# A change to a kernel

A Trainium2 kernel in raw Bass. Each change is traced through the code before it is run; then its result is given, and at the end why.

## The inputs

The reference program's inputs, by name, type and shape:

~~~text
x: float32 [12500, 128]
src: int32 [212500]
dst: int32 [212500]
edge_type_9: int32 [212500]
L0_gnn_W_msg: float32 [128, 128]
L0_gnn_b_msg: float32 [128]
L0_gnn_edge_embed: float32 [9, 128]
L0_gnn_W_ih: float32 [384, 128]
L0_gnn_W_hh: float32 [384, 128]
L0_gnn_b_ih: float32 [384]
L0_gnn_b_hh: float32 [384]
L1_gnn_eps: float32 []
L1_gnn_W1: float32 [128, 128]
L1_gnn_b1: float32 [128]
L1_gnn_gamma: float32 [128]
L1_gnn_beta: float32 [128]
L1_gnn_W2: float32 [128, 128]
L1_gnn_b2: float32 [128]
~~~

## The kernel

This version passes the check below. Parts that the changes do not touch are left out, as marked.

~~~python
from contextlib import ExitStack
import concourse.bass as bass
from concourse import mybir
N, F, E, TYPES = 12500, 128, 212500, 9
P = 128
BLOCKS = -(-N // P)
NPAD = BLOCKS * P
COLS = 1664
EPAD = COLS * P
TILES = EPAD // P
TPP = TILES // P
STEPS = E // P + BLOCKS
# ... lines 13 to 17 left out
GPC = CH // G
# ... lines 19 to 28 left out
RSLOTS = 4
BODIES = CHUNKS // RSLOTS
# ... lines 31 to 33 left out
SW = SB * P
RW = 136
PIECES, HALVES = 3, 2
TROWS = HALVES * PIECES * TYPES
KEY = F
FAR = 255.0
NBK = BLOCKS + 1
PADNODE = BLOCKS * P
LNG = 7
LNW = LNG * P
LN_TURNS = BLOCKS // LNG
NBUF = 4
NHI, NLO = 13, 8
DCOLS = 8
DPIECE = P
DPIECES = COLS // DPIECE
DROWS, DW = DCOLS * NHI, DCOLS * NLO
DIG_AT = 3
NG = 2
GW = NG * P
TURNS = BLOCKS // NG
ACT_BLOCKS = 46
VG = 4
VGROUPS = (BLOCKS - ACT_BLOCKS) // VG
FIN = 7
WIDE = 4 * P
# ... lines 60 to 67 stand in the diff
SCHUNKS = [-(-(n + BLOCKS) // CH) for n in PASSES]
FIRST_C = [sum(SCHUNKS[:z]) for z in range(NPASS)]
TILES_BY = [sum(PASSES[:z + 1]) for z in range(NPASS)]
# ... lines 71 to 78 stand in the diff
SS = -(-SUMS // P)
ROWS_D = SUMS * P
def pick_phases():
    turns = TURNS // 2
    plan, at = [(0, 1, None, 0, 0), (1, turns, None, 0, 0), (turns, turns + 1, None, 0, 0)], turns + 1
    for z in range(NPASS - 1):
        a = -(-(-(-(TILES_BY[z] + BLOCKS) // CH)) // 2)
        assert at <= a
        plan.append((at, a, None, 0, 0))
        s, n, rate = FIRST_C[z], SCHUNKS[z], SUM_RATE[z]
        plan.append((a, a + 1, s, rate, rate))
        full = n // rate
        plan.append((a + 1, a + full, s + rate, rate, rate))
        at = a + full
        if n % rate:
            plan.append((at, at + 1, s + full * rate, n % rate, rate))
            at += 1
    assert at <= PAIRS
    plan.append((at, PAIRS, None, 0, 0))
    return [p for p in plan if p[1] > p[0]]
PICK_PHASES = pick_phases()
D_OWN = NPASS * DW
D_BLK = D_OWN + NPASS * NLO
D_COL = D_BLK + NPASS * DROWS
# ... lines 103 to 107 left out
for _name, _width in (("ident", P), ("ones", P), ("before", P), ("iota", P), ("iota_p", 1), ("thr", NBK), ("node", NBK),
                      ("blk", NBK), ("step", SS), ("done", SS), ("lneps", 1), ("bneps", 1), ("pad", RW),
# ... lines 110 to 112 left out
def build_gnn(nc, x, edges, dst_next, weights, bias_cols, embed, b_msg, b2, eps1, consts, out):
    f32, i32, bf16 = mybir.dt.float32, mybir.dt.int32, mybir.dt.bfloat16
    ALU, ACT, AX = mybir.AluOpType, mybir.ActivationFunctionType, mybir.AxisListType
    ds = bass.ds
    ctx = ExitStack()
    with ctx:
# ... lines 119 to 123 left out
        def S(name):
            if name not in held:
                held[name] = ctx.enter_context(nc.semaphore(name))
            return held[name]
        def wait(engine, name, value):
            if not isinstance(value, int) or value > 0:
# ... lines 130 to 132 left out
        table_d = nc.dram_tensor("msg_table", (NPAD + 1, F), f32).ap()
# ... lines 134 to 136 left out
        sumrow_d = nc.dram_tensor("sum_block_offsets", (SS * P,), i32).ap()
        loc_d = nc.dram_tensor("step_targets", (SW, P), bf16).ap()
        rows_d = nc.dram_tensor("rows_by_src", (ROWS_D, RW), f32).ap()
        x1_d = nc.dram_tensor("x_after_layer0", (NPAD, F), f32).ap()
        H = sb("H", [P, NPAD])
        Y = sb("Y", [P, NPAD + (G - 1) * P])
# ... lines 143 to 173 left out
        lastrow = rowtab[64:65, GROUPS + TGROUPS:GROUPS + TGROUPS + 2 * NPASS * BLOCKS].rearrange("p (a b) -> p a b", a=2)
        base_s = sb("base_s", [P, NPASS, NBK])
# ... lines 176 to 185 left out
        viol = H[:, 0:COLS]
        tile_lt = viol[:, 0:NBK * TPP].rearrange("p (b t) -> p b t", t=TPP)
        blktmp = Y[:, 7 * COLS:7 * COLS + 1024].bitcast(bf16)[:, 0:SB * (BLOCKS - 1)] \
            .rearrange("p (s b) -> p s b", s=SB)
        fld = [Y[:, k * SW:(k + 1) * SW] for k in range(7)]
        fldi = [v.bitcast(i32) for v in fld]
# ... lines 192 to 196 left out
        digits = ranked[:, :, :].rearrange("p a c -> p (a c)")
# ... lines 198 to 200 left out
        skeys = [stepE[:, 2 * CH * RW + k * G * P:2 * CH * RW + (k + 1) * G * P] for k in range(2)] \
            + [digits[:, 0:G * P], blk1hf.bitcast(f32)[:, 0:G * P]]
# ... lines 203 to 225 left out
        step_at, bstep_s, part_s, boff_s = small(SS), small(SS), small(SS), small(SS, i32)
# ... lines 227 to 237 left out
        mvn = small(BLOCKS * 2)
        sdn, rstdn, nbn = small(BLOCKS), small(BLOCKS), small(BLOCKS)
        fin_mv = small(2)
        lastf = small(BLOCKS)
# ... lines 242 to 246 left out
        def bank(k):
            return ps[:, k, :]
# ... lines 249 to 281 left out
        def sum_loop(engine, body):
            with engine.Fori(0, FBODIES) as j:
                for r in range(RSLOTS):
                    body(j * RSLOTS, j, r)
            for r in range(FCH - FBODIES * RSLOTS):
                body(FBODIES * RSLOTS, FBODIES, r)
# ... lines 288 to 294 left out
        def rows_used(r):
            return 16 * len(range(r, OV, 2)) if r < 2 else 0
# ... lines 297 to 313 left out
        def _(sp):
# ... lines 315 to 318 left out
            def load_x(i):
                sp.dma_start(xbuf[i % NBUF].rearrange("p (b f) -> p b f", f=F), xv[:, i * LNG:(i + 1) * LNG, :]) \
# ... lines 321 to 331 left out
            sp.dma_start(bmsgb, b_msg.rearrange("(a f) -> a f", a=1).to_broadcast([TROWS, F])).then_inc(S("w_in"), 16)
            sp.dma_start(b2b[:, :], b2.rearrange("(a f) -> a f", a=1).to_broadcast([P, F])).then_inc(S("w_in"), 16)
# ... lines 334 to 339 left out
            sp.dma_start(table_d[NPAD:NPAD + 1, :], const("pad")[0:1, 0:F]).then_inc(S("tab_pad"), 16)
# ... lines 341 to 352 left out
            for i in range(LN_TURNS):
# ... lines 354 to 358 left out
                if i == 2:
                    sp.wait_ge(S("packed_ready"), 1)
                    sp.dma_start(fldi[1][:, 0:TILES].rearrange("p (a e) -> p a e", e=P),
# ... lines 362 to 364 left out
                sp.dma_start(table_d[0:NPAD, :].rearrange("(b p) f -> p b f", p=P)[:, i * LNG:(i + 1) * LNG, :],
                             tabt[i % NBUF].rearrange("p (b f) -> p b f", f=F)).then_inc(S(f"tab_out{i % NBUF}"), 16)
            sp.wait_ge(S("loc_ready"), 1)
            sp.dma_start(loc_d.rearrange("(s p) e -> p s e", p=P),
                         fld[1].bitcast(bf16)[:, 0:SW].rearrange("p (s e) -> p s e", e=P)).then_inc(S("loc_out"), 16)
            sp.wait_ge(S("lastrow_set"), 1)
            fixed = 0
            for z in range(NPASS):
                for c in range(USED[z] // CH, SCHUNKS[z]):
                    q = max(0, USED[z] - c * CH)
                    sp.dma_start(rows_d.rearrange("(c p k) w -> c p k w", p=P, k=CH)[FIRST_C[z] + c][:, q:CH, :],
                                 const("pad").unsqueeze(1).to_broadcast([P, CH - q, RW])).then_inc(S("pads_out"), 16)
# ... lines 377 to 386 left out
            def relay(j, r):
# ... lines 388 to 390 left out
                if not isinstance(m, int) or m >= LEAD:
# ... lines 392 to 395 left out
            padded = NPASS * BLOCKS
# ... lines 397 to 416 left out
            def cell_in(i, k):
                sp.dma_start(cell_x[k].rearrange("p (b f) -> p b f", f=F), xv[:, ds(i * NG, NG), :]) \
                    .then_inc(S(f"cell_x{k}"), 16)
            def x1_out(i):
                x1v = x1_d.rearrange("(b p) f -> p b f", p=P)
                sp.wait_ge(S("x1_kept"), i + 1)
                sp.dma_start(x1v[:, ds(i * NG, NG), :], H[:, ds(i * GW, GW)].rearrange("p (b f) -> p b f", f=F)) \
# ... lines 424 to 455 left out
            loc_in(1, 1)
            def feed(j, k, sums, first, own):
                c = j * 2 + k
                if first in FIRST_C:
                    z = FIRST_C.index(first)
                    landed(z)
                    for s, h in ((first, first % 2), (first + 1, 1 - first % 2)):
                        wait(sp, "sum_done", (s - 1) * GPC)
                        srows_in(s, h)
                if not (isinstance(c, int) and c + 2 >= CHUNKS):
                    sp.wait_ge(S("pick_oh"), (c + 1) * GPC)
                    loc_in(c + 2, k)
                for s, h in sums:
                    after = [FIRST_C[z + 1] for z in range(NPASS - 1) if isinstance(s, int) and s < FIRST_C[z + 1]]
                    if not (isinstance(s, int) and s + 2 >= after[0]):
                        sp.wait_ge(S("sum_done"), (s + 1) * GPC)
                        srows_in(s + 2, h)
            pick_loop(sp, feed)
            sp.wait_ge(S("picked"), GROUPS)
            landed(NPASS - 1)
            def rows_in(c, r):
                sp.dma_start(rrows[r].rearrange("p a w -> p (a w)"), rows_v[ds(c + OV, 1), :, :].rearrange("a p w -> (a p) w")) \
                    .then_inc(S(f"rows_in{r}"), 16)
# ... lines 479 to 487 stand in the diff
            fin_in(0)
            def next_rows(j):
                for r in range(RSLOTS):
                    sp.wait_ge(S("sum_done"), ((j - 1) * RSLOTS + r + 3) * GPC + OV * GPC)
                    rows_in(j * RSLOTS + r, r)
            with sp.Fori(1, FBODIES - 1) as j:
                next_rows(j)
                fin_in(j)
            next_rows(FBODIES - 1)
            fin_in(FBODIES - 1, BLOCKS - (FBODIES - 1) * RSLOTS * XB)
            for r in range(FCH - FBODIES * RSLOTS):
                sp.wait_ge(S("sum_done"), ((FBODIES - 1) * RSLOTS + r + 3) * GPC + OV * GPC)
                rows_in(FBODIES * RSLOTS + r, r)
            for i in range(FIN):
                sp.wait_ge(S("out_ready"), -(-((i + 1) * FINW) // WIDE))
                sp.dma_start(ov[:, i * (BLOCKS // FIN):(i + 1) * (BLOCKS // FIN), :],
                             H[:, i * FINW:(i + 1) * FINW].rearrange("p (b f) -> p b f", f=F)).then_inc(S("out_done"), 16)
            sp.wait_ge(S("out_done"), FIN * 16)
        @block.gpsimd
        def _(pool):
            pool.wait_ge(S("flag_set"), 1)
            unsorted = pool.value_load(flag[0:1, 0:1], min_val=0, max_val=1)
            with pool.If(unsorted == 0):
                pool.wait_ge(S("packed_out"), 16)
            with pool.If(unsorted != 0):
                with pool.Fori(0, COLS // G) as n:
                    pool.wait_ge(S("sort_pos"), n + 1)
                    plain(pool)
                    for q in range(G):
                        pool.indirect_dma_start(
                            out=packed_d.rearrange("a (b c) -> (a b) c", c=1),
                            out_offset=bass.IndirectOffsetOnAxis(ap=possl[:, q:q + 1], axis=0),
# ... lines 520 to 524 left out
            for s in range(SB):
                pool.indirect_dma_start(out=fldi[0][:, s * P:(s + 1) * P], out_offset=None, in_=packed_d[:, :],
                                        in_offset=bass.IndirectOffsetOnAxis(ap=tile_i[:, s:s + 1], axis=0)) \
# ... lines 528 to 539 left out
            def gather(b, h):
                pool.wait_ge(S("idx_ready"), b + 1)
                for g in range(BGROUPS):
# ... lines 543 to 546 left out
                    for q in range(G):
                        pool.indirect_dma_start(out=ring[:, r * G + q, 0:F], out_offset=None, in_=table_d[:, :],
                                                in_offset=bass.IndirectOffsetOnAxis(
                                                    ap=idxslot[:, h, g * G + q:g * G + q + 1], axis=0)) \
                            .then_inc(S(f"ring_dma{r}"), 16)
                    if g == BGROUPS // 2 and not (isinstance(b, int) and b == BATCHES - 1):
# ... lines 553 to 564 left out
            def scatter(b, h):
                pool.wait_ge(S("idx_ready"), BATCHES + b + 1)
                for g in range(BGROUPS):
# ... lines 568 to 570 left out
                    for q in range(G):
                        pool.indirect_dma_start(
                            out=rows_d[:, :], out_offset=bass.IndirectOffsetOnAxis(
                                ap=idxslot[:, h, g * G + q:g * G + q + 1], axis=0),
                            in_=ring[:, r * G + q, :], in_offset=None).then_inc(S(f"ring_dma{r}"), 16)
                    if g == BGROUPS // 2 and not (isinstance(b, int) and b == BATCHES - 1):
                        place_idx(b + 1, 1 - h, posE)
            pool.wait_ge(S("pads_out"), 16 * sum(SCHUNKS[z] - USED[z] // CH for z in range(NPASS)) + NPASS * BLOCKS * 32)
# ... lines 579 to 581 left out
            def key_onehots(c0, j, r):
                k = r % 2
                pool.wait_ge(S(f"rows_in{r}"), j * 16 + 16 + rows_used(r))
                pool.wait_ge(S("sum_done"), (c0 + r + 1 + OV) * GPC)
# ... lines 586 to 591 left out
        def _(act):
# ... lines 593 to 604 left out
            def keep_hT(i):
# ... lines 606 to 608 left out
                nc.scalar.copy(H[:, a:a + 512], bank(2 * k))
                nc.scalar.copy(H[:, a + 512:a + LNW], bank(2 * k + 1)[:, 0:LNW - 512]).then_inc(S("hT_ready"), 1)
# ... lines 611 to 636 left out
            def zero_y(a, b):
                m = (b - a) // 512 * 512
                nc.scalar.copy(Y[:, a:a + m].rearrange("p (a b) -> p a b", b=512),
                               zeros_b[:, :].unsqueeze(1).to_broadcast([P, m // 512, 512]))
# ... lines 641 to 705 left out
            def norm1(b):
                return nc.scalar.activation(H[:, ds(b * P, P)], H[:, ds(b * P, P)], ACT.Relu,
# ... lines 708 to 713 left out
            def move_rows(j, r):
# ... lines 715 to 717 left out
                nc.scalar.copy(ring[:, r * G:(r + 1) * G, KEY:KEY + 1], skeyE[:, ds(m * G, G)].unsqueeze(2))
                act.wait_ge(S("picked"), last)
                nc.scalar.copy(ring[:, r * G:(r + 1) * G, 0:F],
                               bank(r % GPC).rearrange("p (q f) -> p q f", f=F)).then_inc(S("row_moved"), 1)
# ... lines 722 to 731 left out
            def key_onehots(c0, j, r):
                k = r % 2
                act.wait_ge(S(f"rows_in{r}"), j * 16 + 16 + rows_used(r))
                act.wait_ge(S("sum_done"), (c0 + r + 1 + OV) * GPC)
# ... lines 736 to 741 left out
                for g in range(GPC):
                    act.wait_ge(S("bank_free"), (c0 + r + OV) * GPC + g + 1)
# ... lines 744 to 760 left out
        def _(dve):
            vs = nc.vector
            seq = [0]
            def link(ins):
                seq[0] += 1
                ins.then_inc(S("dve_seq"), 1)
                dve.wait_ge(S("dve_seq"), seq[0])
# ... lines 768 to 789 left out
            def digit_onehots(i):
                wait(dve, "hist_ps", i - 1)
                a = i * DPIECE
                vs.tensor_tensor(hi_oh[i % 2].rearrange("p (c h) -> p c h", h=NHI),
                                 hi_b[:, a:a + DPIECE].unsqueeze(2).to_broadcast([P, DPIECE, NHI]),
                                 iota_b[:, 0:NHI].unsqueeze(1).to_broadcast([P, DPIECE, NHI]), ALU.is_equal)
                vs.tensor_tensor(lo_oh[i % 2].rearrange("p (c h) -> p c h", h=NLO),
                                 lo_b[:, a:a + DPIECE].unsqueeze(2).to_broadcast([P, DPIECE, NLO]),
                                 iota_b[:, 0:NLO].unsqueeze(1).to_broadcast([P, DPIECE, NLO]), ALU.is_equal) \
# ... lines 799 to 802 left out
            link(vs.tensor_copy(before_b[:, :], const("before")))
# ... lines 804 to 807 left out
            vs.tensor_reduce(vcol, viol, axis=AX.X, op=ALU.add).then_inc(S("viol_summed"), 1)
            link(vs.tensor_copy(tile_end, raw_dst[:, P - 1:COLS:P]))
            dve.wait_ge(S("viol_summed"), 1)
            link(vs.tensor_tensor(tile_lt, tile_end.unsqueeze(1).to_broadcast([P, NBK, TPP]),
                                  const("node").unsqueeze(2).to_broadcast([P, NBK, TPP]), ALU.is_lt))
            vs.tensor_reduce(part_d, tile_lt, axis=AX.X, op=ALU.add).then_inc(S("tiles_counted"), 1)
# ... lines 814 to 829 left out
            with dve.If(unsorted != 0):
# ... lines 831 to 846 left out
                with dve.Fori(0, COLS // G) as n:
                    vs.tensor_tensor(sort_1h, dblk[:, ds(n * G, G)].unsqueeze(1).to_broadcast([P, NBK, G]),
                                     const("blk").unsqueeze(2).to_broadcast([P, NBK, G]), ALU.is_equal).then_inc(S("sort_oh"), 1)
# ... lines 850 to 852 left out
                    vs.tensor_reduce(possl, sort_mul.rearrange("p b q -> p q b"), axis=AX.X, op=ALU.add)
# ... lines 854 to 856 left out
            def step_blocks(first, bstep, tmp):
                link(vs.tensor_tensor(tmp, const("step")[:, 0:SB].unsqueeze(2).to_broadcast([P, SB, BLOCKS - 1]),
                                      first[:, 1:BLOCKS].unsqueeze(1).to_broadcast([P, SB, BLOCKS - 1]), ALU.is_ge))
                link(vs.tensor_reduce(bstep, tmp, axis=AX.X, op=ALU.add))
            vs.memset(bank(6)[:, 0:NPASS * DW], 0.0)
# ... lines 862 to 872 left out
            link(vs.tensor_tensor(tile_cmp, part_d[:, 1:BLOCKS].unsqueeze(1).to_broadcast([P, G, BLOCKS - 1]),
                                  tile_thr.unsqueeze(2).to_broadcast([P, G, BLOCKS - 1]), ALU.is_lt))
            link(vs.tensor_reduce(tiles_at, tile_cmp, axis=AX.X, op=ALU.add))
# ... lines 876 to 899 left out
            def digit_fields():
                dve.wait_ge(S("packed_in"), 16)
                link(vs.tensor_scalar(packed, fldi[1][:, 0:TILES], 28, None, ALU.logical_shift_right))
                link(vs.tensor_copy(hi_b, packed))
                link(vs.tensor_scalar(packed, fldi[1][:, 0:TILES], 25, NLO - 1, ALU.logical_shift_right, ALU.bitwise_and))
# ... lines 905 to 916 left out
            link(vs.tensor_tensor(digits[0:DROWS, 0:NPASS * DW].rearrange("p (z w) -> p z w", w=DW),
                                  bank(6)[0:DROWS, 0:NPASS * DW].rearrange("p (z w) -> p z w", w=DW),
                                  const("diag")[0:DROWS, :].unsqueeze(1).to_broadcast([DROWS, NPASS, DW]), ALU.mult))
            nc.vector.sem_inc(S("hist_read"), 1)
            LOC, SRC, VAL = fld[4], fld[3], fld[5]
            v3 = lambda a: a.rearrange("p (s e) -> p s e", e=P)
            dve.wait_ge(S("packed_in"), 16)
            link(vs.tensor_scalar(fldi[2][:, 0:TILES], fldi[1][:, 0:TILES], 18, None, ALU.logical_shift_right))
            vs.tensor_copy(SRC[:, 0:TILES], fldi[2][:, 0:TILES]).then_inc(S("field"), 1)
            dve.wait_ge(S("field"), 1)
            dve.wait_ge(S("step_tiles_in"), SB * 16)
            own = digits[0:DROWS, D_OWN:D_OWN + NPASS * NLO].rearrange("p (z l) -> p z l", l=NLO)
            link(vs.tensor_reduce(own, digits[0:DROWS, 0:NPASS * DW].rearrange("p (z j l) -> p z l j", l=NLO, z=NPASS),
                                  axis=AX.X, op=ALU.add))
            vs.tensor_tensor(digits[0:DROWS, D_BLK:D_BLK + NPASS * DROWS].rearrange("p (z h l) -> p z h l", l=NLO, z=NPASS),
                             own.unsqueeze(2).to_broadcast([DROWS, NPASS, NHI, NLO]),
                             const("own_hi")[0:DROWS, :].unsqueeze(1).unsqueeze(3).to_broadcast([DROWS, NPASS, NHI, NLO]),
                             ALU.mult).then_inc(S("src_digits"), 1)
            dve.wait_ge(S("fields_moved"), 4)
            dve.wait_ge(S("src_col"), 1)
            vs.tensor_copy(digits[0:DROWS, D_COL:D_COL + NPASS], bank(7)[0:DROWS, 512 - NPASS:512]).then_inc(S("src_counted"), 1)
            link(vs.tensor_scalar(fldi[1], fldi[0], 4, 16383, ALU.logical_shift_right, ALU.bitwise_and))
            link(vs.tensor_tensor(v3(LOC), v3(fldi[1]), boff_f.unsqueeze(2).to_broadcast([P, SB, P]), ALU.subtract))
            link(vs.tensor_scalar(VAL, LOC, 0.0, None, ALU.is_ge))
            link(vs.scalar_tensor_tensor(out=VAL, in0=LOC, scalar=float(P), in1=VAL, op0=ALU.is_lt, op1=ALU.mult))
            link(vs.scalar_tensor_tensor(out=LOC, in0=LOC, scalar=-FAR, in1=VAL, op0=ALU.add, op1=ALU.mult))
            link(vs.tensor_scalar(LOC, LOC, FAR, None, ALU.add))
            vs.tensor_copy(lastf[:, 3:4], LOC[:, 0:1]).then_inc(S("field"), 1)
# ... lines 945 to 954 stand in the diff
                                  const("blk").unsqueeze(1).to_broadcast([P, NPASS, NBK]), ALU.add))
            for z in range(NPASS):
                m = vs.tensor_scalar(base_s[:, z, :], firsts3[:, z, :], float(FIRST_C[z] * CH), float(P), ALU.add, ALU.mult)
            m.then_inc(S("base_s"), 1)
            link(vs.tensor_scalar(fldi[3], fldi[0], 15, None, ALU.bitwise_and))
            vs.tensor_copy(VAL, fldi[3]).then_inc(S("field"), 1)
            lastv = lastrow
            for z in range(NPASS):
                last = firsts3[64:65, z, 1:NBK]
                vs.tensor_scalar(lastv[:, 0, z * BLOCKS:(z + 1) * BLOCKS], last, float(FIRST_C[z] * CH - 1), None, ALU.add)
                link(vs.tensor_scalar(lastv[:, 1, z * BLOCKS:(z + 1) * BLOCKS], last, float(FIRST_C[z] * CH - 2), 0.0,
                                      ALU.add, ALU.max))
            dve.wait_ge(S("starts_ps_s"), 1)
            low = digits[64:65, 0:2 * NPASS * BLOCKS].bitcast(i32).rearrange("p (a b) -> p a b", a=2)
            link(vs.tensor_scalar(low, lastv, CH - 1, None, ALU.bitwise_and))
            link(vs.tensor_scalar(lastv, lastv, 4, 11, ALU.logical_shift_right, ALU.logical_shift_left))
            link(vs.tensor_tensor(lastv, lastv, low, ALU.bitwise_or))
            tmp = fldi[2][:, 0:TILES]
            vs.memset(sblkE[:, TILES:TILES + G], 0.0)
            link(vs.tensor_scalar(tmp, srcI, 7, None, ALU.logical_shift_right))
            link(vs.tensor_copy(sblkE[:, 0:TILES], tmp))
            link(vs.tensor_scalar(tmp, srcI, P - 1, None, ALU.bitwise_and))
            link(vs.tensor_copy(skeyE[:, :], tmp))
            nc.vector.sem_inc(S("fields_read"), 1)
            def step_onehots(c, k):
                wait(dve, "agg_done", (c - 1) * GPC)
                vs.tensor_tensor(type_slots(k), typE[:, ds(c * CH, CH)].unsqueeze(2).unsqueeze(3).to_broadcast([P, CH, PIECES, TYPES]),
                                 iota_ps[:, 0:TYPES].unsqueeze(1).unsqueeze(1).to_broadcast([P, CH, PIECES, TYPES]),
                                 ALU.is_equal)
                vs.tensor_tensor(oh[:, k, :, :], locE[:, ds(c * CH, CH)].unsqueeze(2).to_broadcast([P, CH, P]),
                                 iota_ps.unsqueeze(1).to_broadcast([P, CH, P]), ALU.is_equal).then_inc(S("oh_ready"), 1)
            def block_onehots(n, slot):
                wait(dve, "rank_counted", n - 3)
                vs.tensor_tensor(own_blocks(slot), sblkE[:, ds(n * G, G)].unsqueeze(2).to_broadcast([P, G, NBK]),
                                 blk_ps.unsqueeze(1).to_broadcast([P, G, NBK]), ALU.is_equal).then_inc(S("blk_made"), 1)
            def block_sums(n, slot):
                dve.wait_ge(S("blk_made"), n + 1)
                vs.tensor_reduce(blks[:, slot, :], own_blocks(slot).rearrange("p q b -> p b q"), axis=AX.X, op=ALU.add) \
# ... lines 993 to 995 left out
            def group_offsets(c, row=steprow, regs=regs):
                vs.load(regs, row[0:1, ds(c * CH, CH)].rearrange("p (g q) -> p g q", q=G)[:, :, 0])
                return [dve.snap(r, min_val=0, max_val=(BLOCKS - 1) * P) for r in regs]
            def layer0(j, k, ranks=True):
                c = j * 2 + k
                offs = group_offsets(c)
                for g in range(GPC):
                    n = c * GPC + g
                    if ranks:
                        dve.wait_ge(S("rank_ps"), n + 1)
                        own_ranks = ranked[:, g % 2, :].rearrange("p (q b) -> p q b", q=G)
                        vs.tensor_tensor(own_ranks, rank_ps.unsqueeze(1).to_broadcast([P, G, NBK]), own_blocks(g), ALU.mult) \
# ... lines 1008 to 1010 left out
                        vs.tensor_reduce(posE[:, ds(n * G, G)], own_ranks, axis=AX.X, op=ALU.add)
                        block_sums(n + 1, (g + 1) % G)
                    if g == 2 and not (isinstance(c, int) and c == CHUNKS - 1):
                        step_onehots(c + 1, 1 - k)
                    if isinstance(n, int) and n == 0:
                        dve.wait_ge(S("y_zero"), 1)
                    dve.wait_ge(S("agg_done"), n + 1)
                    wait(dve, "agg_added", n)
                    yb = Y[:, ds(offs[g], 512)]
                    vs.tensor_tensor(yb, yb, bank(1 + g), ALU.add).then_inc(S("agg_added"), 1)
            dve.wait_ge(S("steprow_in"), 64)
            dve.wait_ge(S("fields_moved"), 12)
            for k in range(NBUF):
                dve.wait_ge(S(f"tab_out{k}"), len(range(k, LN_TURNS, NBUF)) * 16)
            vs.tensor_copy(iota_ps, iota_f)
            vs.memset(ring[:, :, F:RW], 0.0).then_inc(S("ring_tails"), 1)
            link(vs.tensor_copy(blk_ps, const("blk")))
            step_onehots(0, 0)
            block_onehots(0, 0)
            block_sums(0, 0)
            nc.vector.sem_inc(S("lastrow_set"), 1)
            for k in range(2):
                layer0(0, k)
            with dve.Fori(1, TCHUNKS // 2) as j:
# ... lines 1035 to 1047 stand in the diff
                pos, own = posE[:, q:TILES:G], sblkE[:, q:TILES:G]
                ta, tb = digits[:, 0:TGROUPS].bitcast(i32), blk1hf[:, 0:2 * TGROUPS].bitcast(i32)
                for a in range(q):
                    link(vs.tensor_tensor(ta, own, sblkE[:, a:TILES:G], ALU.is_equal))
                    link(vs.tensor_tensor(pos, pos, ta, ALU.add))
                vs.tensor_scalar(ta, pos, 127, 4, ALU.bitwise_and, ALU.logical_shift_left)
                link(vs.tensor_scalar(tb, pos, 7, CH - 1, ALU.logical_shift_right, ALU.bitwise_and))
                link(vs.tensor_tensor(ta, ta, tb, ALU.bitwise_or))
                link(vs.tensor_scalar(tb, pos, 11, 11, ALU.logical_shift_right, ALU.logical_shift_left))
                link(vs.tensor_tensor(pos, ta, tb, ALU.bitwise_or))
            for c in range(TCHUNKS, CHUNKS):
                layer0(c // 2, c % 2, ranks=False)
                if c - TCHUNKS < G:
                    positions(c - TCHUNKS)
                if c - TCHUNKS == G - 1:
                    nc.vector.sem_inc(S("posE_ready"), 1)
                    sum_blocks()
            def cell_turn(i, k, j=None):
                first, last = (i, i) if isinstance(i, int) else (4, TURNS - 1)
                o = 1 - k
                gate, blend, add = last < TURNS, first >= 1 and last - 1 < TURNS, first >= 2 and last - 2 < TURNS
                var, keep = first >= 3 and last - 3 < TURNS, first >= 4
                if keep:
                    dve.wait_ge(S("bn3"), i - 3)
# ... lines 1072 to 1077 left out
                if blend:
                    dve.wait_ge(S("cand"), i)
                    wait(dve, "hn_ps", i - 2)
                    vs.tensor_tensor(hnbuf[o], H[:, ds((i - 1) * GW, GW)], nbuf[o], ALU.subtract).then_inc(S("cell_h"), 1)
# ... lines 1082 to 1087 left out
                if var:
                    dve.wait_ge(S("x1_kept"), i - 2)
                    plain(dve)
                    for b in range(NG):
                        m = vs.bn_stats(stats[:, b * 6:(b + 1) * 6], H[:, ds((i - 3) * GW + b * P, P)])
                    m.then_inc(S("bn2"), 1)
                if add:
                    dve.wait_ge(S("hn_ps"), i - 1)
                    dve.wait_ge(S(f"cell_x{k}"), j * 16)
                    vs.tensor_tensor(H[:, ds((i - 2) * GW, GW)], cell_x[k], bank(4 + k)[:, 0:GW], ALU.add) \
# ... lines 1098 to 1116 left out
            def norm_scaled(i):
                v = H[:, (ACT_BLOCKS + i * VG) * P:(ACT_BLOCKS + (i + 1) * VG) * P]
# ... lines 1119 to 1123 left out
            def norm_relu(i):
                v = H[:, (ACT_BLOCKS + i * VG) * P:(ACT_BLOCKS + (i + 1) * VG) * P]
# ... lines 1126 to 1144 left out
            def sum_keys(s, k, g):
                if g == 0:
                    dve.wait_ge(S(f"rows_in{k}"), rows_turn(s, k))
                wait(dve, "sum_done", (s - 1) * GPC + g + 1)
                vs.tensor_tensor(skeys[g].rearrange("p (q e) -> p q e", e=P),
                                 srows[k][:, g * G:(g + 1) * G, KEY:KEY + 1].to_broadcast([P, G, P]),
                                 iota_f.unsqueeze(1).to_broadcast([P, G, P]), ALU.is_equal).then_inc(S("key_oh_v"), 1)
            def sum_add(s, g, offs):
                n = s * GPC + g
                dve.wait_ge(S("sum_done"), n + 1)
                wait(dve, "bank_free", n)
                yb = Y[:, ds(offs[g], 512)]
                vs.tensor_tensor(yb, yb, bank(GPC + g), ALU.add).then_inc(S("bank_free"), 1)
            def picks_and_sums(j, k, sums, first, own):
                layer1_pick(j, k)
                if own:
                    own_rows(j * 2 + k, k)
                offs = []
                for i, (s, h) in enumerate(sums):
                    offs.append(group_offsets(s, sumrow, (regs, regs_o)[i % 2]))
                    for g in range(GPC):
                        sum_keys(s, h, g)
                        if i:
                            sum_add(sums[i - 1][0], g, offs[i - 1])
                for g in range(GPC if sums else 0):
                    sum_add(sums[-1][0], g, offs[-1])
            dve.wait_ge(S("steprow_in"), 96)
            pick_loop(dve, picks_and_sums)
            def key_onehots(c0, j, r, piece):
                k = r % 2
                dve.wait_ge(S(f"rows_in{r}"), j * 16 + 16 + rows_used(r))
                dve.wait_ge(S("sum_done"), (c0 + r + 1 + OV) * GPC)
                a, b = (piece * 2 + 1 if piece else 0), piece * 2 + 3
                vs.tensor_tensor(oh[:, k, a:b, :], rrows[r][:, a:b, KEY:KEY + 1].to_broadcast([P, b - a, P]),
                                 iota_f.unsqueeze(1).to_broadcast([P, b - a, P]), ALU.is_equal).then_inc(S("key_oh_v"), 1)
# ... lines 1180 to 1186 stand in the diff
            def layer1_sum(c0, j, r):
                offs = group_offsets(c0 + r + OV, sumrow)
                for g in range(GPC):
                    n = (c0 + r + OV) * GPC + g
                    if g < V_PIECES and not (isinstance(c0, int) and c0 + r == FCH - 1):
                        if r < RSLOTS - 1:
                            key_onehots(c0, j, r + 1, g)
                        else:
                            key_onehots(c0 + RSLOTS, j + 1, 0, g)
                    dve.wait_ge(S("sum_done"), n + 1 + 2 * GPC)
                    dve.wait_ge(S("bank_free"), n + 2 * GPC)
                    yb = Y[:, ds(offs[g], 512)]
                    vs.tensor_tensor(yb, yb, bank(r % 2 * GPC + g), ALU.add).then_inc(S("bank_free"), 1)
                if not (isinstance(j, int) and j == 0):
                    add_b2(j - 1, r)
            dve.wait_ge(S("picked"), GROUPS)
            nc.vector.sem_inc(S("bank_free"), 2 * GPC)
            for piece in range(V_PIECES):
                key_onehots(0, 0, 0, piece)
            for r in range(RSLOTS):
                layer1_sum(0, 0, r)
            with dve.Fori(1, FBODIES) as j:
                for r in range(RSLOTS):
                    layer1_sum(j * RSLOTS, j, r)
            for r in range(FCH - FBODIES * RSLOTS):
                layer1_sum(FBODIES * RSLOTS, FBODIES, r)
            def lin1_stats(i, k, w):
                w = w if w == WIDE else N - (WTURNS - 1) * WIDE
                dve.wait_ge(S("lin1"), i + 1)
                vs.bn_stats(fin_stats[:, ds(i * 6, 6)], Y[:, ds(i * WIDE, w)]).then_inc(S("lin1_stats"), 1)
            wide_loop(dve, lin1_stats)
            dve.wait_ge(S("lin1_stats"), WTURNS)
            link(vs.bn_aggr(fin_mv, fin_stats))
            vs.tensor_scalar(negmu, fin_mv[:, 0:1], -1.0, None, ALU.mult)
            nc.vector.sem_inc(S("fin_var"), 1)
            dve.wait_ge(S("bsd_ready"), 1)
            link(vs.reciprocal(brs, bsd))
            link(vs.tensor_tensor(scale_c, brs, bcol[:, 7:8], ALU.mult))
            vs.scalar_tensor_tensor(out=shift_c, in0=negmu, scalar=scale_c, in1=bcol[:, 8:9],
                                    op0=ALU.mult, op1=ALU.add).then_inc(S("bn_ready"), 1)
            def final(i, k, w):
                dve.wait_ge(S("lin2_ps"), i + 1)
                o = H[:, ds(i * WIDE, w)]
# ... lines 1230 to 1233 left out
        def _(pe):
# ... lines 1235 to 1241 left out
            with pe.If(unsorted != 0):
# ... lines 1243 to 1245 left out
                mm(sort_ps, ident, start_d.unsqueeze(2).to_broadcast([P, NBK, G]), start=True, stop=True)
# ... lines 1247 to 1258 left out
            def messages(i):
                pe.wait_ge(S("hT_ready"), i + 1)
                wait(pe, "tab_ready", i)
                for b in range(LNG):
                    o = mm(bank(4 + b // 4)[:, b % 4 * P:(b % 4 + 1) * P],
                           H[:, i * LNW + b * P:i * LNW + (b + 1) * P], wT[:, 0, :], start=True, stop=True)
                o.then_inc(S("m_ready"), 1)
            def digit_counts(i):
                pe.wait_ge(S("hist_oh"), i + 1)
                z = sum(i * P >= t for t in TILES_BY)
                for a in range(DPIECE // DCOLS):
                    m = mm(bank(6)[0:DROWS, z * DW:(z + 1) * DW], hi_oh[i % 2][:, a * DROWS:(a + 1) * DROWS],
                           lo_oh[i % 2][:, a * DW:(a + 1) * DW], start=False, stop=True, skip_group_check=True)
                m.then_inc(S("hist_ps"), 1)
            for i in range(LN_TURNS + 1):
                if i < LN_TURNS:
                    hT(i)
                if i == 1:
                    pe.wait_ge(S("w_in"), 176)
                    pe.wait_ge(S("step_tables"), 1)
                    nc.tensor.transpose(bank(7)[0:TABR, 0:P], tables_f[:, :], ident).then_inc(S("tables_T"), 1)
                if i >= 1:
                    messages(i - 1)
                if i >= DIG_AT:
                    digit_counts(i - DIG_AT)
            for i in range(LN_TURNS + 1 - DIG_AT, DPIECES):
                digit_counts(i)
            pe.wait_ge(S("hist_read"), 1)
            for f, (src_f, need) in enumerate(((fld[3], 1), (fld[4], 2), (fld[5], 3))):
                pe.wait_ge(S("field"), need)
# ... lines 1289 to 1295 stand in the diff
                for a in range(4):
                    if f >= 2:
                        pe.wait_ge(S("fields_moved"), (f - 2) * 4 + a + 1)
                    for s in range(a * 4, min(a * 4 + 4, SB if f else TB)):
                        o = nc.tensor.transpose(bank((f % 2) * 4 + a)[:, s % 4 * P:(s % 4 + 1) * P],
                                                src_f[:, s * P:(s + 1) * P], ident)
                    o.then_inc(S("fields_T"), 1)
                if f == 0:
                    pe.wait_ge(S("tab_ready"), LN_TURNS)
                    pe.wait_ge(S("src_digits"), 1)
                    for z in range(NPASS):
                        m = mm(bank(7)[0:DROWS, 512 - NPASS + z:512 - NPASS + z + 1],
                               digits[0:DROWS, D_BLK + z * DROWS:D_BLK + (z + 1) * DROWS], ones_f[0:DROWS, 0:1],
                               start=True, stop=True)
                    m.then_inc(S("src_col"), 1)
            regs = [pe.alloc_register(f"step_off{q}") for q in range(CH)]
            slots = [pe.alloc_register(f"step_slot{q}") for q in range(CH)]
            def step_offsets(c, row=steprow):
                nc.tensor.load(regs, row[0:1, ds(c * CH, CH)])
            def step_slots(c):
                nc.tensor.load(slots, slotrow[:, ds(c * CH, CH)])
            def wait_tiles(name, n):
                pe.wait_ge(S(name), pe.value_load(needrow[:, ds(n, 1)], min_val=1, max_val=TGROUPS))
            def rel(g, q):
                first = pe.snap(regs[g * G], min_val=0, max_val=(BLOCKS - 1) * P)
                own = pe.snap(regs[g * G + q], min_val=0, max_val=(BLOCKS - 1) * P)
                return nc.s_assert_within(pe.snap(own - first), 0, q * P,
                                          skip_runtime_bounds_check_because="consecutive steps' blocks differ by 0 or 1")
            def sum_rows(g, k, n):
                for q in range(G):
# ... lines 1326 to 1328 left out
                    mm(o, oh[:, k, s, :], ringf[:, ds(tile, F)], start=False, stop=True, skip_group_check=True)
# ... lines 1330 to 1347 left out
            def layer0(j, k, ranks=True, fresh=None):
# ... lines 1349 to 1352 left out
                for g in range(GPC):
                    n = c * GPC + g
                    count_types(g, k, n)
                    if ranks:
                        if not isinstance(n, int) or n > 0:
                            pe.wait_ge(S("rank_read"), n)
                            rank_after((g + 3) % G).then_inc(S("rank_counted"), 1)
                        if fresh is not None and g == 0:
                            mm(rank_ps, ident, base_s[:, fresh, :], start=True, stop=True)
# ... lines 1362 to 1370 left out
            pe.wait_ge(S("base_s"), 1)
            for z in range(NPASS):
                a, b = (TILES_BY[z] - PASSES[z]) // (2 * CH), TILES_BY[z] // (2 * CH)
# ... lines 1374 to 1388 left out
            def gates(i, k):
                pe.wait_ge(S("msg_moved"), i + 1)
                wait(pe, "cand_in", i - 1)
                msg, h = Y[:, ds(i * GW, GW)], H[:, ds(i * GW, GW)]
# ... lines 1393 to 1416 left out
            def h2T(c, k):
                wait(pe, "h2_done", c - 1)
                for b in range(NG):
                    m = nc.tensor.transpose(bank(4 + k)[:, b * P:(b + 1) * P], H[:, ds(c * GW + b * P, P)], ident)
                m.then_inc(S("h2_ps"), 1)
            picked_ps = ps[:, 0:GPC, :].rearrange("p a b -> p (a b)")
            def picks(j, k, own):
# ... lines 1424 to 1428 left out
                for g in range(GPC):
# ... lines 1430 to 1432 left out
                    for q in range(G):
                        off = pe.snap(regs[g * G + q], min_val=0, max_val=(BLOCKS - 1) * P)
                        slot = pe.snap(slots[g * G + q], min_val=0, max_val=(CH - 1) * P)
                        m = mm(picked_ps[:, ds(slot, P)], pick[g][:, q * P:(q + 1) * P], H[:, ds(off, P)],
                               start=False, stop=True, skip_group_check=True)
                    m.then_inc(S("picked"), 1)
            def overlapped_sum(s, h):
                step_offsets(s, sumrow)
                for g in range(GPC):
                    pe.wait_ge(S("key_oh_v"), s * GPC + g + 1)
                    wait(pe, "bank_free", (s - 1) * GPC + g + 1)
                    mm(bank(GPC + g)[:, P:], zeros_b[:, 0:P], zeros_b[:, P:], start=True, stop=True)
                    for q in range(G):
                        o = bank(GPC + g)[:, 0:P] if q == 0 else ps[:, GPC + g, ds(rel(g, q), P)]
                        m = mm(o, srows[h][:, g * G + q, 0:F], skeys[g][:, q * P:(q + 1) * P],
                               start=q == 0, stop=True, skip_group_check=True)
                    m.then_inc(S("sum_done"), 1)
            def picks_and_sums(j, k, sums, first, own):
                picks(j, k, own)
                if first == 0:
                    pe.wait_ge(S("h2_done"), TURNS)
                for s, h in sums:
                    overlapped_sum(s, h)
            pe.wait_ge(S("steprow_in"), 96)
            pe.wait_ge(S("h2_act"), ACT_BLOCKS // 2)
            pe.wait_ge(S("h2_vec"), VGROUPS)
            pick_loop(pe, picks_and_sums, TURNS // 2)
            def layer1_sum(c0, j, r):
                k = r % 2
                step_offsets(c0 + r + OV, sumrow)
                for g in range(GPC):
                    if g * G < OH_V:
                        pe.wait_ge(S("key_oh_v"), (c0 + r + 1) * V_PIECES + OV * GPC)
                    if (g + 1) * G > OH_V:
                        pe.wait_ge(S("key_oh_p"), c0 + r + 1)
                    if (g + 1) * G > OH_V + OH_P:
                        pe.wait_ge(S("key_oh_a"), c0 + r + 1)
                    pe.wait_ge(S("bank_zero"), (c0 + r) * GPC + g + 1)
                    for q in range(G):
                        s = g * G + q
                        o = bank(r % 2 * GPC + g)[:, 0:P] if q == 0 else ps[:, r % 2 * GPC + g, ds(rel(g, q), P)]
# ... lines 1474 to 1479 stand in the diff
            def lin1(i, k, w):
                wait(pe, "lin1", i - WSLOTS + 1)
                mm(bank(4 + k)[:, 0:w], wT[:, 7, :], Y[:, ds(i * WIDE, w)], start=True, stop=True).then_inc(S("lin1_ps"), 1)
            wide_loop(pe, lin1)
            def lin2(i, k, w):
                pe.wait_ge(S("z_ready"), i + 1)
                wait(pe, "out_ready", i - WSLOTS + 1)
                for b in range(w // P):
                    m = mm(bank(k)[:, b * P:(b + 1) * P], fin_z[k][:, b * P:(b + 1) * P], wT[:, 8, :], start=True, stop=True)
                m.then_inc(S("lin2_ps"), 1)
            wide_loop(pe, lin2)
def shape_constants(np):
    c = np.zeros((P, CF_W), np.float32)
    def put(name, value):
        a, w = CF[name]
        c[:, a:a + w] = value
    put("ident", np.eye(P))
    put("ones", 1.0)
    put("before", np.triu(np.ones((P, P)), 1))
    put("iota", np.arange(P))
    put("iota_p", np.arange(P)[:, None])
    put("thr", np.arange(NBK) - 0.5)
    put("node", np.arange(NBK) * P - 0.5)
    put("blk", np.arange(NBK))
    steps = np.arange(SS) * P + np.arange(P)[:, None]
    put("step", steps)
    put("done", -(BLOCKS - 1.0) * sum((steps >= FIRST_C[z] * CH) for z in range(1, NPASS)))
# ... lines 1507 to 1514 left out
def kernel(x, src, dst, edge_type_9, L0_gnn_W_msg, L0_gnn_b_msg, L0_gnn_edge_embed, L0_gnn_W_ih, L0_gnn_W_hh,
# ... lines 1516 to 1524 left out
    mats = [a(L0_gnn_W_msg)] + [w_ih[k * F:(k + 1) * F] for k in range(3)] + [w_hh[k * F:(k + 1) * F] for k in range(3)] \
        + [a(L1_gnn_W1), a(L1_gnn_W2)]
    b_ih, b_hh = a(L0_gnn_b_ih).reshape(3, F), a(L0_gnn_b_hh).reshape(3, F)
    arrays = {
        "in_x": np.concatenate([a(x), np.zeros((NPAD - N, F), np.float32)]),
        "in_edges": np.stack([edge_rows(dst, PADNODE), edge_rows(src, PADNODE), edge_rows(edge_type_9, 0)]),
        "in_dst_next": edge_rows(a(dst)[1:], PADNODE),
        "in_weights": np.ascontiguousarray(np.concatenate([m.T for m in mats], axis=1)),
        "in_bias_cols": np.ascontiguousarray(np.stack([*b_ih, *b_hh, a(L1_gnn_b1), a(L1_gnn_gamma), a(L1_gnn_beta)], axis=1)),
# ... lines 1534 to 1541 left out
    out = nc.dram_tensor("out_x", (NPAD, F), mybir.dt.float32, kind="ExternalOutput").ap()
# ... lines 1543 to 1545 left out
~~~

## The check

Each version is built for the chip and then run in the instruction-level simulator with its race detector on. The run must end, and the outputs must be finite and agree with the reference within bounds. A version can fail by a data race, a semaphore race, a deadlock, NaN or inf, wrong values, a read of memory that it has not written, or a refusal by the build. The simulator fills memory that was never written with NaN and refuses most reads of bytes that still belong to an earlier tile. The race detector takes semaphore waits and drains, with what follows from them, as order. Queue order serves between TensorE's matmuls and transposes, except in the row-tile case below; on another engine it does not order a compute instruction's write after an earlier compute instruction's read, whatever the distance. It also counts as data races, when nothing orders them, two engines on one PSUM bank and 32-partition quadrant, reads included; two matmuls from different row tiles of one tiling mode into one bank and quadrant; and two Pool instructions in which different Q7 cores both read or both write the same 16 partitions, the cores being counted from each operand's start partition. A wait on an engine's compute instruction covers its earlier compute instructions. Most reads of SBUF or PSUM bytes last written under another tensor's name are refused, padding included.

## Change 1, to the kernel above

~~~diff
--- before.py
+++ after.py
@@ -60,8 +60,8 @@
 WTURNS = -(-NPAD // WIDE)
 WSLOTS = 4
 FINW = NPAD // FIN
-PASSES = (896, 512, 256)
-SUM_RATE = (4, 6)
+PASSES = (896, 384, 256, 128)
+SUM_RATE = (6, 4, 8)
 NPASS = len(PASSES)
 PADS = EPAD - E
 USED = [n + BLOCKS for n in PASSES[:-1]] + [(PASSES[-1] * P - PADS) // P + BLOCKS]
@@ -71,8 +71,9 @@
 OV = FIRST_C[-1]
 FCH = SCHUNKS[-1]
 FBODIES = FCH // RSLOTS
-XB = 5
+XB = 10
 XLAST = (BLOCKS - (FBODIES - 1) * RSLOTS * XB) // (FCH - FBODIES * RSLOTS)
+XPIECES = 16 * -(-BLOCKS // XB)
 XPARTS = (FBODIES - 1) * RSLOTS + FCH - FBODIES * RSLOTS
 ALLC = OV + FCH
 SUMS = ALLC * CH
@@ -479,9 +480,10 @@
             x1v = x1_d.rearrange("(b p) f -> p b f", p=P)
             ov = out.rearrange("(b p) f -> p b f", p=P)
             def fin_in(i, n=RSLOTS * XB):
-                for h in range(2):
-                    sp.dma_start(H[:, ds(i * (RSLOTS * XB * F) + h * (n // 2 * F), n // 2 * F)].rearrange("p (b f) -> p b f", f=F),
-                                 x1v[:, ds(i * (RSLOTS * XB) + h * (n // 2), n // 2), :]).then_inc(S("fin_x"), 16)
+                for a in range(0, n, XB):
+                    w = min(XB, n - a)
+                    sp.dma_start(H[:, ds(i * (RSLOTS * XB * F) + a * F, w * F)].rearrange("p (b f) -> p b f", f=F),
+                                 x1v[:, ds(i * (RSLOTS * XB) + a, w), :]).then_inc(S("fin_x"), 16)
             sp.wait_ge(S("sum_done"), OV * GPC)
             for r in range(RSLOTS):
                 rows_in(r, r)
@@ -945,10 +947,10 @@
             vs.tensor_copy(fld[1].bitcast(bf16)[:, 0:SW], LOC).then_inc(S("loc_ready"), 1)
             dve.wait_ge(S("starts_ps_s"), 1)
             dve.wait_ge(S("fields_moved"), 8)
-            early = NPASS - 1
-            starts, firsts = fldi[1][:, 896:896 + NPASS * NBK], fld[1][:, 1200:1200 + NPASS * NBK]
+            early = 2
+            starts, firsts = fldi[1][:, 896:896 + NPASS * NBK], fld[1][:, 1300:1300 + NPASS * NBK]
             vs.tensor_copy(starts[:, 0:early * NBK], bank(7)[:, 256:256 + early * NBK])
-            link(vs.tensor_copy(starts[:, early * NBK:], bank(3)[:, 256:256 + NBK]))
+            link(vs.tensor_copy(starts[:, early * NBK:], bank(3)[:, 256:256 + (NPASS - early) * NBK]))
             link(vs.tensor_scalar(starts, starts, 7, None, ALU.logical_shift_right))
             firsts3 = firsts.rearrange("p (z b) -> p z b", b=NBK)
             link(vs.tensor_tensor(firsts3, starts.rearrange("p (z b) -> p z b", b=NBK),
@@ -1035,13 +1037,16 @@
                 for k in range(2):
                     layer0(j, k)
             def sum_blocks():
-                tmp = digits.bitcast(bf16)[:, 0:SS * (BLOCKS - 1)].rearrange("p (s b) -> p s b", s=SS)
+                cuts = (0, SS // 2, SS)
                 vs.tensor_scalar(step_at, const("step"), float(P), None, ALU.mult)
                 link(vs.tensor_copy(bstep_s, const("done")))
                 for z in range(NPASS):
-                    link(vs.tensor_tensor(tmp, step_at.unsqueeze(2).to_broadcast([P, SS, BLOCKS - 1]),
-                                          base_s[:, z, 1:BLOCKS].unsqueeze(1).to_broadcast([P, SS, BLOCKS - 1]), ALU.is_ge))
-                    link(vs.tensor_reduce(part_s, tmp, axis=AX.X, op=ALU.add))
+                    for a, b in zip(cuts, cuts[1:]):
+                        tmp = digits.bitcast(bf16)[:, 0:(b - a) * (BLOCKS - 1)].rearrange("p (s b) -> p s b", s=b - a)
+                        link(vs.tensor_tensor(tmp, step_at[:, a:b].unsqueeze(2).to_broadcast([P, b - a, BLOCKS - 1]),
+                                              base_s[:, z, 1:BLOCKS].unsqueeze(1).to_broadcast([P, b - a, BLOCKS - 1]),
+                                              ALU.is_ge))
+                        link(vs.tensor_reduce(part_s[:, a:b], tmp, axis=AX.X, op=ALU.add))
                     link(vs.tensor_tensor(bstep_s, bstep_s, part_s, ALU.add))
                 vs.tensor_scalar(boff_s, bstep_s, float(P), None, ALU.mult).then_inc(S("src_tables"), 1)
             def positions(q):
@@ -1180,7 +1185,7 @@
             b2_blocks = b2b[:, :].unsqueeze(1)
             def add_b2(i, r):
                 if r == 0:
-                    dve.wait_ge(S("fin_x"), i * 32 + 32)
+                    dve.wait_ge(S("fin_x"), XPIECES if isinstance(i, int) and i == FBODIES - 1 else i * 64 + 64)
                 w = XLAST if isinstance(i, int) and i == FBODIES - 1 else XB
                 v = H[:, ds(i * (RSLOTS * XB * F) + r * w * F, w * F)].rearrange("p (b f) -> p b f", f=F)
                 vs.tensor_tensor(v, v, b2_blocks.to_broadcast([P, w, F]), ALU.add).then_inc(S("b2_added"), 1)
@@ -1289,7 +1294,7 @@
                 if f == 1:
                     pe.wait_ge(S("src_counted"), 1)
                     for z in range(NPASS):
-                        o = bank(7)[:, 256 + z * NBK:256 + (z + 1) * NBK] if z < NPASS - 1 else bank(3)[:, 256:256 + NBK]
+                        o = bank(7 if z < 2 else 3)[:, 256 + z % 2 * NBK:256 + (z % 2 + 1) * NBK]
                         m = mm(o, digits[0:DROWS, D_COL + z:D_COL + z + 1].to_broadcast([DROWS, P]),
                                const("before")[0:DROWS, 0:NBK], start=True, stop=True)
                     m.then_inc(S("starts_ps_s"), 1)
@@ -1474,6 +1479,7 @@
                         m = mm(o, rrows[r][:, s, 0:F], oh[:, k, s, :], start=False, stop=True, skip_group_check=True)
                     m.then_inc(S("sum_done"), 1)
             pe.wait_ge(S("bank_clear"), TGROUPS + GPC)
+            pe.wait_ge(S("bank_free"), OV * GPC)
             nc.tensor.sem_inc(S("sum_done"), 2 * GPC)
             sum_loop(pe, layer1_sum)
             pe.wait_ge(S("bank_free"), (ALLC + 2) * GPC)
~~~

### Trace

1. Diff order.
- `PASSES` becomes four passes and `SUM_RATE` gets three rates; NPASS, USED, SCHUNKS, FIRST_C, OV, FCH and SS follow.
- `XB` 5 to 10, new `XPIECES`.
- `fin_in` issues pieces of XB blocks into H on `fin_x`.
- `early` becomes 2, `starts` widens and `firsts` moves inside `fld[1]`; bank 3 now supplies two passes.
- `sum_blocks` splits its compare in `digits` in two.
- `add_b2` has new `fin_x` thresholds.
- PE's start counts go two to bank 7 and two to bank 3.
- PE gains `pe.wait_ge(S("bank_free"), OV * GPC)` before `sem_inc(S("sum_done"), 2 * GPC)`.

2. Constants. CH=16 and G=4 follow from the code's use, so GPC=4. PASSES sum to 896+384+256+128 = 1664 = TILES. With PADS=492, USED = 994, 482, 354, 124+98 = 222. SCHUNKS = 63, 31, 23, 15; FIRST_C = 0, 63, 94, 117. OV=117, FCH=15, FBODIES=3, ALLC=132, SUMS=2112, SS=17. TILES_BY = 896, 1280, 1536, 1664, all multiples of 128, so `z = sum(i * P >= t ...)` splits the digit pieces exactly, and the `2 * CH` pair bounds are 28, 40, 48, 52.

3. Does `pick_phases` still fit PAIRS=55? TURNS//2=24, so `at`=25.
- z=0: a=32, 63 chunks at rate 6: ten trips to 42, remainder 3 to 43.
- z=1: a = ceil(87/2) = 44, 31 at rate 4: seven to 51, remainder 3 to 52.
- z=2: a = ceil(103/2) = 52, 23 at rate 8: two to 54, remainder 7 to 55.
Both asserts hold (43≤44, 52≤52, 55≤55), and the empty last phase is filtered out.

4. Can the prefetch `srows_in(s + 2, h)` run past a pass in a loop phase, where s is symbolic? The last looped s values are 59 and 90, and the one-pair phase of pass 2 ends at 109; s+2 = 61, 92, 111, below 63, 94, 117. Remainder phases have integer s: 60 loads 62, 61 stops; 91 loads 93; 114 loads 116. Rates are even, so slot parity stays fixed per pass. Each new pass waits `(s - 1) * GPC`, which covers chunk s-2, the last user of that slot. Even chunks below 117 number 59 and odd 58, which is what `rows_used` gives for r=0 and r=1.

5. Does `landed(2)` at pair 52 block its own producers? Picks for chunks 0 to 103 are in earlier pairs, and their targets were loaded by `loc_in` before pair 52. Steps for 1536 tiles plus 98 blocks fill at most 103 chunks. Nothing SP does at pair 52 is needed for them. The body of `landed` is left out.

6. Fits in `digits`. `ranked` is used as two slots of G*NBK=396, so 792 words. D_OWN=256, D_BLK=288, D_COL=288+416=704, end 708. `low` takes 2*4*98 = 784, which fits by 8 words. The compare as bf16 has 1584 elements; undivided it would need 17*97=1649, but the cuts 0, 8, 17 give at most 9*97=873.

7. `sum_blocks` ordering: is tmp overwritten by the second half while the first is reduced? Every compare and reduce is inside `link`, which waits on `dve_seq`, so each reuse follows completion. `step_at` is not linked itself, but the linked copy of `done` follows it and a wait covers earlier instructions. `part_s[:, 0:8]` and `[:, 8:17]` cover all 17 columns before the add. `done` loops over `range(1, NPASS)`, subtracting 97 per started later pass, so four passes are handled.

8. PSUM starts. Passes 0 and 1 use bank 7 columns 256 to 454; passes 2 and 3 use bank 3, the same columns. Source-column outputs in bank 7 begin at 508. Transposes in bank 3 are the last of 13 blocks for f=0 (columns 0 to 128) and the last two of 14 for f=2 (0 to 256); bank 7 for f=1 uses 0 to 256. No columns overlap. Bank 6 needs 256 columns of its 512.

9. Bank conflict on bank 3? PE writes starts after `src_counted`, which DVE signals after `fields_moved` ≥ 4, so ACT has finished f=0. DVE reads after `starts_ps_s`. PE's next bank 3 writes, f=2, wait for `field` 3, incremented by the VAL copy that follows the linked starts read. DVE's bank 7 read follows `fields_moved` ≥ 8. The Trainium skill's PSUM page makes bank and quadrant the unit of collision, and these waits separate every pair of engines there. Each start matmul has `start=True` and is complete in itself, so a later one clearing the bank's bits harms no sum.

10. `fld[1]` ranges: bf16 targets use words 0 to 896, starts 896 to 1292, firsts 1300 to 1696, within SW=1792. The copy from bank 3 is 2*99=198 wide on both sides, and PE wrote all of it. The lastrow slice is 784 long from column 856, ending at 1640; rowtab's declaration is left out, as is that of `sumrow`. These sizes cannot be settled.

11. Values: the largest base is below 2112*128=270336 = ROWS_D. It is exact in fp32. Pad edges add about four steps to the final pass, 226 at most against 240.

12. Residual input. fin_in(0) issues 4 DMAs, the one-trip loop `Fori(1, 2)` 4 more, and fin_in(2, 18) two, of 10 and 8 blocks. Totals are 64, 128, 160, matching `i * 64 + 64` for i=0,1 and XPIECES=16*10=160. XLAST=(98-80)//3=6, so the last adds cover blocks 80 to 98. Does the larger piece hit H while PE still reads it? SP has waited `picked` ≥ GROUPS before any of them.

13. Can fin_in(1) increments help satisfy DVE's wait for 64? SP issues it after chunk 3's `sum_done`, which does not order the DVE wait in turn j=1. The DMA page of the Trainium skill warns that two DMAs in flight on one semaphore can do this. The former 32-per-turn scheme had the same relation between SP, PE and DVE; the change alters the count but adds no new kind of producer or queue. This stays a small risk rather than a finding.

14. New PE wait. DVE's `sum_add` increments `bank_free` once per overlapped group, 468 in all, and of PE each needs only `sum_done` that PE has already issued. DVE reaches 468 before its own bulk increment, so no cycle forms. The wait keeps the bulk `sum_done` from preceding DVE's last overlapped waits. Later, ACT's threshold 469 for the first bank is reached by DVE's bulk 8.

15. `next_rows`: for c=(j-1)*4+r the count 468+8+(c+1)*4 equals the threshold; three trailing chunks 12 to 14 are loaded likewise.

16. Weighing. No certain fault is found. The riskiest new access is the second start block in bank 3, closed by `src_counted`, `starts_ps_s` and `field`. Remaining doubt lies in the omitted row sizes and the shared `fin_x`. The forecast is a pass.

Verdict before the run: it passes the check (chance of passing: 77 in 100).

### Result

The version failed with a semaphore race.

~~~text
SemaphoreRace: PE (I-53609) waits for semaphore $203 bank_free >= 468, which can be met by DVE (I-12617) (incremented it to 465), DVE (I-12624) (incremented it to 466), DVE (I-12631) (incremented it to 467), DVE (I-12638) (incremented it to 468) and also by DVE (I-12617) (incremented it to 465), DVE (I-12624) (incremented it to 466), DVE (I-12631) (incremented it to 467), DVE (I-12644) (incremented it to 476): on hardware the wait may pass after either.
~~~

## Trying a fix

The message says PE's wait `bank_free` >= 468 can pass on DVE's increments to 465, 466, 467 and 468, or on the first three and I-12644, which leads to 476. OV*GPC is 117*4 = 468, so the first four are the last `sum_add` additions. The jump of 8 is `nc.vector.sem_inc(S("bank_free"), 2 * GPC)`, which waits only for `picked` and is not tied to completion of the last addition: 467+8 already exceeds 468. The change's added `pe.wait_ge(S("bank_free"), OV * GPC)` exposes this. PE needs that wait before its own bulk `sum_done`, so it stays. A repair can put DVE's bulk increment after its 468 counted ones; a DVE wait for OV*GPC does so. It also closes the same gap ahead of ACT's first printed threshold, 469.

~~~diff
--- before.py
+++ after.py
@@ -1206,4 +1206,5 @@
                     add_b2(j - 1, r)
             dve.wait_ge(S("picked"), GROUPS)
+            dve.wait_ge(S("bank_free"), OV * GPC)
             nc.vector.sem_inc(S("bank_free"), 2 * GPC)
             for piece in range(V_PIECES):
~~~

DVE now sees all 468 additions complete before it adds 8, so the bulk increment follows every increment PE's wait counts. No cycle forms: of PE the last addition needs only sums issued before its new wait, and no count changes. What remains is a second fault that the first hid: `fin_x`, shared by the residual DMAs of successive turns, or the row buffers whose sizes are left out. The former `fin_x` scheme had the same ordering, so a pass is more likely. Chance of passing: 80 in 100.

The patched version passed the check.

The run confirms that the race is gone and that no second fault shows in the check; the patched version was not run on a chip. The new wait cures the fault. It gives up only DVE's passing ahead of its own last addition. "PE needs that wait" is not proven: `bank_clear` is raised in left-out lines, the kernel passed without the wait, and no run tested that hunk alone.

## Why change 1 failed

The Trainium skill's PSUM page states that a sequencer-only increment waits for earlier instructions to be dispatched, not completed. Before the change PE's overlapped waits on `bank_free` ended at 404 of 408, and DVE's last `sum_done` wait put them ahead of the bulk 8. The early pass is possible on a chip too. Harm there is not settled: the last add reads bank 7, chunk r=0 uses banks 0 to 3.

The trace in hindsight. Step 14 reached the right lines and closed them wrongly: "DVE reaches 468 before its own bulk increment, so no cycle forms." It tested only for deadlock and took issue order on DVE as completion order. It even noted the bulk 8, for ACT's threshold 469, without asking whether it could meet PE's 468.

Step 13 was closed partly on the earlier scheme having the same relation. SP's `next_rows(1)` waits up to `sum_done` 492, and `add_b2(0, 0)` runs only in turn j=1, so the four DMAs of `fin_in(1)` may be in flight when DVE waits for 64. The patched version keeps those lines. Its pass does not settle the DMA page's warning about completion order on a chip.

To carry over. Two increments of one semaphore that nothing orders can stand in for each other in a wait. When a wait is added on a semaphore that an engine raises both by completions and by a bare `sem_inc`, check whether the bare increment can meet the threshold while an earlier completion is missing. The bare increment is safe when it is ordered after the wait, as it was for PE's overlapped waits up to 404 before the change. It is also safe when it is ordered after the completions that the wait counts, by a wait or a drain that cannot pass without them, as in the patch. The wait for `picked` gives neither order for PE's 468.
